# Tail of the router pipeline: early expert-tile row gathers moved into freed weight and input staging buffers, with list loads and engine order rearranged to match

A Trainium2 kernel in raw Bass, reviewed for correctness before it was run.

## The reference

~~~python
import numpy as np
import jax
import jax.numpy as jnp
def _softmax(x, axis=-1):
    return jax.nn.softmax(x, axis=axis)
def _gelu(x):
    return jax.nn.gelu(x, approximate=True)
def _silu(x):
    return jax.nn.silu(x)
def _sigmoid(x):
    return jax.nn.sigmoid(x)
def _layernorm(x, axis=-1, eps=1e-05):
    m = jnp.mean(x, axis=axis, keepdims=True)
    v = jnp.var(x, axis=axis, keepdims=True)
    return (x - m) / jnp.sqrt(v + eps)
def _scatter_add(tgt, idx, src, axis=0):
    return tgt.at[idx].add(src)
def _segment_sum(src, seg, n):
    return jax.ops.segment_sum(src, seg, n)
kernel_name = 'mk_flamingo_gated_d1_seqx_r4_30bc59'
def setup_inputs(seed: int=0):
    np.random.seed(seed)
    _w = jnp.asarray
    def _rec_inputs():
        import jax
        import jax.numpy as jnp
        _rk = jax.random.key(seed)
        x = -0.000125 + 0.9999 * jax.random.normal(jax.random.fold_in(_rk, 1), (32, 112, 512), jnp.float32)
        _lenS = 112 - jax.random.randint(jax.random.fold_in(_rk, 7), (32,), 0, max(1, 112 // 4) + 1, jnp.int32)
        _lenS2 = 375 - jax.random.randint(jax.random.fold_in(_rk, 8), (32,), 0, max(1, 375 // 4) + 1, jnp.int32)
        _ctx_2048P = jax.random.normal(jax.random.fold_in(_rk, 11), (32, 16, 512), jnp.float32)
        _ctx_2048c = jax.random.dirichlet(jax.random.fold_in(_rk, 511), 0.3 * jnp.ones((16,), jnp.float32), (32, 375))
        _ctx_2048t = jnp.einsum('bsk,bkd->bsd', _ctx_2048c, _ctx_2048P)
        _ctx_2048t = _ctx_2048t * jax.lax.rsqrt(jnp.mean(jnp.square(_ctx_2048t)) + 1e-12) * 0.953939
        ctx_2048 = -0.000514642 + 1.00011 * (_ctx_2048t + 0.3 * jax.random.normal(jax.random.fold_in(_rk, 611), (32, 375, 512), jnp.float32))
        _validS = jnp.arange(112)[None, :] < _lenS[:, None]
        _validS2 = jnp.arange(375)[None, :] < _lenS2[:, None]
        _causal = jnp.tril(jnp.ones((112, 112), dtype=bool))
        mask_BxS2_bk0 = jnp.logical_not(jnp.broadcast_to(_validS2[:, :], (32, 375)))
        _g = jax.random.normal(jax.random.fold_in(_rk, 9001), (2, 1), jnp.float32)
        _g = jnp.sign(_g) * jnp.maximum(jnp.abs(_g), 1.0) + (_g == 0) * 1.0
        g_xattn = _g[0]
        g_ffn = _g[1]
        return (x, ctx_2048, mask_BxS2_bk0, g_xattn, g_ffn)
    x, ctx_2048, mask_BxS2_bk0, g_xattn, g_ffn = _rec_inputs()
    def _L0_xattn_setup():
        import jax, jax.numpy as jnp
        import numpy as np
        key = jax.random.key(seed)
        k1, k2, k3 = jax.random.split(key, 3)
        B, S, D, M = (8, 512, 512, 128)
        hidden_states = jax.random.normal(k1, (B, S, D), dtype=jnp.float32)
        memory_tokens = jax.random.normal(k2, (B, M, D), dtype=jnp.float32)
        memory_mask = jax.random.randint(k3, (B, M), 0, 2).astype(jnp.bool_)
        return {'hidden_states': hidden_states, 'memory_tokens': memory_tokens, 'memory_mask': memory_mask}
    _L0_xattn_all = _L0_xattn_setup()
    _L0_xattn_in = {k: v for k, v in _L0_xattn_all.items() if k in ()}
    del _L0_xattn_all
    def _L0_ffn_setup():
        import jax, jax.numpy as jnp
        import numpy as np
        B, S, H, E = (4, 512, 512, 8)
        key = jax.random.key(seed)
        k1, k2, k3 = jax.random.split(key, 3)
        x = jax.random.normal(k1, (B, S, H), dtype=jnp.float32)
        Wg = jax.random.normal(k2, (H, E), dtype=jnp.float32) * 0.02
        W = jax.random.normal(k3, (E, H, H), dtype=jnp.float32) * 0.02
        b = jnp.zeros((E, H), dtype=jnp.float32)
        return {'x': x, 'Wg': Wg, 'W': W, 'b': b}
    _L0_ffn_all = _L0_ffn_setup()
    _L0_ffn_in = {k: v for k, v in _L0_ffn_all.items() if k in ('Wg', 'W', 'b')}
    del _L0_ffn_all
    return {'x': x, 'ctx_2048': ctx_2048, 'mask_BxS2_bk0': mask_BxS2_bk0, 'g_xattn': g_xattn, 'g_ffn': g_ffn, 'L0_ffn_Wg': _L0_ffn_in['Wg'], 'L0_ffn_W': _L0_ffn_in['W'], 'L0_ffn_b': _L0_ffn_in['b']}
def reference(x, ctx_2048, mask_BxS2_bk0, g_xattn, g_ffn, L0_ffn_Wg, L0_ffn_W, L0_ffn_b):
    import jax
    import jax.numpy as jnp
    def _L0_xattn_ref(hidden_states, memory_tokens, memory_mask):
        import jax, jax.numpy as jnp
        import numpy as np
        B, S, D = hidden_states.shape
        scale = 1.0 / jnp.sqrt(jnp.asarray(D, hidden_states.dtype))
        scores = jnp.einsum('bsd,bmd->bsm', hidden_states, memory_tokens) * scale
        neg_inf = jnp.asarray(-1e+30, scores.dtype)
        scores = jnp.where(memory_mask[:, None, :], scores, neg_inf)
        attn = jax.nn.softmax(scores, axis=-1)
        readout = jnp.einsum('bsm,bmd->bsd', attn, memory_tokens)
        valid_b = jnp.any(memory_mask, axis=-1)
        out = jnp.where(valid_b[:, None, None], readout, jnp.zeros_like(readout))
        return out
    def _L0_ffn_ref(x, Wg, W, b):
        import jax, jax.numpy as jnp
        import numpy as np
        B, S, H, E = (4, 512, 512, 8)
        logits = jnp.einsum('bsh,he->bse', x, Wg)
        probs = jax.nn.softmax(logits, axis=-1)
        idx = jnp.argmax(probs, axis=-1)
        onehot = jax.nn.one_hot(idx, E, dtype=x.dtype)
        combine = onehot * probs
        y = jnp.einsum('bsh,ehd->bsed', x, W) + b
        out = jnp.einsum('bsed,bse->bsd', y, combine)
        return out
    x = x + jnp.tanh(g_xattn[0]) * _L0_xattn_ref(_layernorm(x, axis=-1), ctx_2048, mask_BxS2_bk0)
    x = x + jnp.tanh(g_ffn[0]) * _L0_ffn_ref(_layernorm(x, axis=-1), L0_ffn_Wg, L0_ffn_W, L0_ffn_b)
    return x
_drawn_inputs = setup_inputs
def setup_inputs(seed=0):
    import zlib
    import numpy as np
    out = dict(_drawn_inputs(seed))
    spreads = {'L0_ffn_b': (0.0, 0.409)}
    factors = {}
    for name, (base, spread) in spreads.items():
        noise = np.random.default_rng([zlib.crc32(name.encode()), seed]).standard_normal(out[name].shape)
        drawn = base * np.exp(spread * noise) if base else spread * noise
        out[name] = jnp.asarray(drawn.astype(out[name].dtype))
    for name, factor in factors.items():
        out[name] = (out[name] * factor).astype(out[name].dtype)
    return out
~~~

## The kernel before

This version passed the check below.

Parts that the change does not touch are left out, as marked.

~~~python
from contextlib import ExitStack
import concourse.bass as bass
from concourse import mybir
F32 = mybir.dt.float32
F32R = mybir.dt.float32r
BF16 = mybir.dt.bfloat16
I32 = mybir.dt.int32
U32 = mybir.dt.uint32
U8 = mybir.dt.uint8
ALU = mybir.AluOpType
ACT = mybir.ActivationFunctionType
AX = mybir.AxisListType
P = 128
EPS = 1e-5
MASKED = -float(2**104)
TURN = 4
class Stage:
    def __init__(self, eng, name, shift):
        self.eng, self.reg = eng, eng.alloc_register(name)
        eng.reg_mov(self.reg, TURN + shift + 1)
    def number(self, j):
        return j.at + 1 if j.turn is None else self.eng.snap(self.reg)
# ... lines 23 to 25 left out
class Count:
    def __init__(self, at, turn=None):
        self.at, self.turn = at, turn
    def plus(self, n):
# ... lines 30 to 46 left out
def loop_end(last):
    return (last - 4) // TURN * TURN
def run(eng, first, last, body, loop_from=TURN, loop_to=None):
    loop_to = loop_end(last) if loop_to is None else loop_to
    for n in range(first, loop_from):
# ... lines 52 to 57 left out
def build(nc, x, ctx, mask, small, w_exp, b_exp, out):
    B, S, D = x.shape
    M = ctx.shape[1]
    E = b_exp.shape[0]
    N = B * S
    KC = D // P
    MC = 3
    MP = M // MC
    MAIN = MP // 16 * 16
    ME = M + M % 2
    SE, MG = S + E, ME + E
    QUAD = S // 32 * 32
    HALF = D // 2
    KS = KC - 1
    SCALE = 1.0 / float(D) ** 0.5
    REGION = 4096
    TILES = (N + E * (P - 1)) // P
    TAIL = loop_end(B - 4)
    SNAP = TAIL - 2
    EARLY = -(-(SNAP * S - E * (P - 1)) // P) // TURN * TURN
    NO_TOKEN = N
    LIST = E * REGION + P
    FILL = 64
    WARM, WARM_MORE = 40, 6
# ... lines 82 to 84 left out
    mid = nc.dram_tensor("mid_rows", (N + 1, D), F32, kind="Internal").ap()
    lst = nc.dram_tensor("token_list", (LIST, 4), F32, kind="Internal").ap()
    with ExitStack() as stack:
        def sb(name, shape, dt=F32):
            return stack.enter_context(nc.sbuf_tensor(name, shape, dt))
        def ps(name):
            return stack.enter_context(nc.psum_tensor(name, [P, 512], F32))
        def sem(name):
            return stack.enter_context(nc.semaphore(name))
# ... lines 94 to 170 left out
        left = sb("left", [1, E])
        jump = sb("jump", [1, E])
        first_row = sb("first_row", [1, 1])
        past = sb("past", [1, TILES - EARLY, E])
        past_jump = sb("past_jump", [1, TILES - EARLY, E])
        t_exp = sb("t_exp", [1, TILES - EARLY])
        t_jump = sb("t_jump", [1, TILES - EARLY])
        t_base = sb("t_base", [1, TILES - EARLY])
        tile_base = sb("tile_base", [1, TILES], I32)
        tile_expert = sb("tile_expert", [1, TILES], I32)
        li = sb("li", [P, TILES, 4])
        take = sb("take", [P, 4], U32)
        put = sb("put", [P, 4], U32)
        rows, biases, res = x_sb, ctx_sb[:, 0:E, E:], ctx_sb[:, E:E + 4, E:]
        rn = sb("rn", [P, 2, D])
        rnT_hi, rnT_lo = (part[:, :, :].rearrange("p k m -> p (k m)")[:, 0:2 * D].rearrange("p (a d) -> p a d", a=2)
                          for part in (ctxT_hi, ctxT_lo))
        ctx_banks = [ps("ctx_ps0"), ps("ctx_ps1")]
        score_ps = [ps("score_ps0"), ps("score_ps1")]
        read_both = stack.enter_context(nc.psum_tensor("read_both", [P, 1024], F32))
        read_a, read_b = read_both[0:S, 512 - HALF - E:512], read_both[0:S, 512:512 + HALF]
        read_ps, pg_ps = read_both[0:S, 512 - HALF:512 + HALF], read_both[0:S, 512 - HALF - E:512 - HALF]
        prob_ps = ps("prob_ps")
        xT_ps = prob_ps
        small_ps = ps("small_ps")
        rank_ps = small_ps[0:S, P + E:P + 2 * E]
        valid_ps = read_both[:, 0:B]
        warm_ps = score_ps[1][:, 0:P]
        wg_sum_ps = small_ps[:, 320:320 + E]
        count_ps = prob_ps[0:1, KC * S:KC * S + E]
        row_ps = ctx_banks
        def ctx_ps(j, k):
            if j.turn is None and j.at == 0 and k >= 2:
                return read_both[:, (k - 2) * 512:(k - 1) * 512]
            return ctx_banks[k % 2]
        y_ps = score_ps
        def chunks(j):
            return slice(MC * j.slot(4), MC * j.slot(4) + MC)
        small_ld, b_ld, mask_ld = sem("small_ld"), sem("b_ld"), sem("mask_ld")
        w_ld = [sem(f"w_ld{i}") for i in range(2)]
        w_hi_ok, w_lo_ok = sem("w_hi_ok"), sem("w_lo_ok")
        x_ld = [sem(f"x_ld{i}") for i in range(4)]
        ctx_ld = [sem(f"ctx_ld{i}") for i in range(4)]
# ... lines 214 to 246 left out
        CONSTS = 14
# ... lines 248 to 281 left out
        def _(sp):
            def load(j):
                sp.dma_start(x_sb[0:S, j.slot(4), :], x_rows[bass.ds(j.times(S), S), :]).then_inc(x_ld[j.slot(4)], 16)
                rows_of = ctx[bass.ds(j.times(1), 1), :, :].rearrange("o (p c) d -> p (o c) d", c=MC)
                sp.dma_start(ctx_sb[0:MAIN, chunks(j), :], rows_of[0:MAIN, :, :]).then_inc(ctx_ld[j.slot(4)], 16)
                sp.dma_start(ctx_sb[MAIN:MP, chunks(j), :], rows_of[MAIN:MP, :, :]).then_inc(ctx_ld[j.slot(4)], 16)
            def load_w(w):
                sp.dma_start(w_raw[:, w.slot(2), :], w_exp[bass.ds(w.times(P), P), :]).then_inc(w_ld[w.slot(2)], 16)
            load(Count(0))
            sp.wait_ge(st1_ok, 1)
# ... lines 292 to 306 left out
            def next_w(i):
                sp.wait_ge(w_lo_ok, i.times(1, 1))
                load_w(i.plus(2))
            def keep(i):
                sp.wait_ge(x2_ok, i.times(1, 1))
                sp.dma_start(mid[bass.ds(i.times(S), S), :], x2[:, i.slot(2), :]).then_inc(mid_st[i.slot(2)], 16)
            def batch(i):
                next_w(i)
                keep(i)
                load(i.plus(4))
            run(sp, 0, B - 5, batch, loop_to=TAIL)
            def load_list(t):
                base = sp.value_load(tile_base[0:1, bass.ds(t.times(1), 1)], min_val=0, max_val=LIST - P)
                if t.at_least(4):
                    sp.wait_ge(take_ok, t.times(1, -3))
                sp.dma_start(li[:, bass.ds(t.times(1), 1), :].rearrange("p o c -> p (o c)"), lst[bass.ds(base, P), :]
                             ).then_inc(list_ld[t.slot(4)], 16)
            for s in range(4):
                sp.wait_ge(list_st[s], 16 * ((SNAP - s + 3) // 4))
            sp.wait_ge(early_map_ok, 2)
            for t in range(4):
                load_list(Count(t))
            batch(Count(B - 5))
            def load_bias(e):
                sp.dma_start(biases[:, e, :], b_exp[e:e + 1, :].to_broadcast([P, D])).then_inc(b_ld, 16)
            next_w(Count(B - 4))
            keep(Count(B - 4))
            next_w(Count(B - 3))
            sp.wait_ge(read_mm, B - 3)
            for e in range(0, MC):
                load_bias(e)
            keep(Count(B - 3))
            sp.wait_ge(read_mm, B - 2)
            for e in range(MC, 2 * MC):
                load_bias(e)
            keep(Count(B - 2))
            sp.wait_ge(read_mm, B - 1)
            for e in range(2 * MC, E):
                load_bias(e)
            keep(Count(B - 1))
            for t in range(4, EARLY):
                load_list(Count(t))
            for s in range(2):
                sp.wait_ge(mid_st[s], 16 * (B // 2))
            for s in range(4):
                sp.wait_ge(list_st[s], 16 * (B // 4))
            sp.wait_ge(late_map_ok, 2)
            run(sp, EARLY, TILES, load_list, loop_from=EARLY)
            for s in range(4):
                sp.wait_ge(out_st[s], 16 * ((TILES - s + 3) // 4))
        @block.gpsimd
        def _(pool):
            pool.memset(ones_bf[:, :], 1.0).then_inc(const, 1)
            pool.memset(ident[:, :], 0.0).then_inc(ident_ok, 1)
            pool.memset(mask_add[:, :], 0.0).then_inc(mask_clear, 1)
            pool.wait_ge(ident_ok, 1)
# ... lines 363 to 379 left out
            def split(w):
                pool.tensor_tensor(w_lo[:, bass.ds(w.times(D), D)], w_raw[:, w.slot(2), :],
                                   w_hi[:, bass.ds(w.times(D), D)].bitcast(F32), ALU.subtract).then_inc(w_lo_ok, 1)
            def stats1(j):
                a = j.slot(2)
                if j.at_least(2):
                    pool.wait_ge(xn_ok, j.times(1, -1))
                pool.wait_ge(mv1_ok, j.times(1, 1))
                pool.tensor_tensor(ve1[:, a, 0:1], mv1[:, a, 1:2], eps[0:S, :], ALU.add).then_inc(ve1_ok, 1)
                pool.tensor_tensor(ve1[:, a, 1:2], mv1[:, a, 0:1], minus[0:S, :], ALU.mult).then_inc(ve1_ok, 1)
                pool.wait_ge(ve1_ok, j.times(2, 1))
                pool.tensor_tensor(ln1[:, a, 0:1], ve1[:, a, 0:1], half[0:S, :], ALU.pow).then_inc(rs1_ok, 1)
                pool.wait_ge(ve1_ok, j.times(2, 2))
                pool.wait_ge(rs1_ok, j.times(1, 1))
                pool.tensor_tensor(ln1[:, a, 1:2], ve1[:, a, 1:2], ln1[:, a, 0:1], ALU.mult).then_inc(nm1_ok, 1)
                if j.at_least(4):
                    pool.wait_ge(lgx_ok, j.times(1, -3))
                pool.tensor_tensor(std1[:, j.slot(4), :], ve1[:, a, 0:1], ln1[:, a, 0:1], ALU.mult).then_inc(std_ok, 1)
            def name(j):
                b = j.slot(4)
                if j.at_least(4):
                    pool.wait_ge(list_st[b], j.rounds(4) * 16)
                pool.tensor_copy(pay[:, b, 0:1], token_ids[0:S, bass.ds(j.times(1), 1)]).then_inc(id_ok, 1)
            def stats2(j):
                a, b = j.slot(2), j.slot(4)
                w = j.plus(1 if j.turn is not None or j.at < B - 2 else 2)
                pool.wait_ge(mv2_ok, j.times(1, 1))
                pool.tensor_tensor(ve2[:, a, 0:1], mv2[:, a, 1:2], eps[0:S, :], ALU.add).then_inc(ve2_ok, 1)
                pool.tensor_tensor(ve2[:, a, 1:2], mv2[:, a, 0:1], minus[0:S, :], ALU.mult).then_inc(ve2_ok, 1)
                if w.within(B):
                    pool.wait_ge(w_ld[w.slot(2)], w.rounds(2) * 16 + 16)
# ... lines 411 to 414 left out
                pool.wait_ge(rs2_ok, j.times(1, 1))
                pool.tensor_tensor(pay[:, b, 3:4], ve2[:, a, 1:2], pay[:, b, 2:3], ALU.mult).then_inc(nm2_ok, 1)
                if w.within(B):
                    split(w)
            def file(j):
# ... lines 420 to 423 left out
                filing.begin(j)
                pool.indirect_dma_start(lst, bass.IndirectOffsetOnAxis(pos[:, j.slot(4):j.slot(4) + 1], 0),
                                        pay[:, j.slot(4), :], None).then_inc(list_st[j.slot(4)], 16)
            def router_constants():
# ... lines 428 to 434 left out
                          allow_small_or_imprecise_dtypes=True).then_inc(const, 1)
                pool.wait_ge(const, 9)
                pool.affine_select(out=acc[:, :], in_=acc_f[:, :], compare_op=ALU.is_ge, fill=0.0, base=-(P - 1),
                                   pattern=[[0, E]], channel_multiplier=1).then_inc(acc_ok, 1)
                pool.affine_select(out=upto[:, :, :], in_=ones[0:1, 0:E * E].rearrange("o (f e) -> o f e", e=E),
                                   compare_op=ALU.is_ge, fill=0.0, base=0,
                                   pattern=[[1, E], [-1, E]], channel_multiplier=0).then_inc(const, 1)
                pool.iota(tile_no[:, :, :], [[1, TILES - EARLY], [0, E]], base=0, channel_multiplier=0,
                          allow_small_or_imprecise_dtypes=True).then_inc(const, 1)
                pool.iota(tile_row[:, :], [[P, TILES - EARLY]], base=0, channel_multiplier=0,
                          allow_small_or_imprecise_dtypes=True).then_inc(const, 1)
                pool.memset(done[:, :], 0.0).then_inc(const, 1)
                pool.memset(cum_cut[:, 0:1], 0.0).then_inc(const, 1)
            def batch(i):
                at = i.at if i.turn is None else 0
                if B - 3 <= at <= B:
                    gather(Count(at - (B - 3)))
                if i.plus(-1).within(B):
                    stats2(i.plus(-1))
                elif i.within(B):
                    pool.wait_ge(w_ld[i.slot(2)], 16)
                    pool.wait_ge(w_hi_ok, 1)
                    split(i)
                if at == B - 2:
                    pool.wait_ge(w_ld[1], 16 * (B // 2))
                    pool.wait_ge(w_hi_ok, B)
                    split(Count(B - 1))
                if at in (B, B + 1):
                    tile(Count(at - B))
                if i.plus(-2).within(B):
                    if i.plus(-2).at == 0 and i.turn is None:
                        pool.wait_ge(fill_st, 32)
                    file(i.plus(-2))
                if i.within(B):
                    name(i)
                if i.plus(3).within(B):
                    stats1(i.plus(3))
                if at == -3:
                    router_constants()
            def gather(t):
                b = t.slot(4)
                now = gathering.number(t)
                if t.at_least(4):
                    pool.wait_ge(y_ok, now - 4)
                elif t.at == 0:
                    for s in range(2):
                        pool.wait_ge(mid_st[s], 16 * (SNAP // 2))
                if not t.at_least(4):
                    pool.wait_ge(x2_ok, B - 3 + t.at)
                pool.wait_ge(take_ok, now)
                gathering.begin(t)
                source = mid[0:SNAP * S, :] if t.turn is None and t.at < 2 * TURN else mid
                pool.indirect_dma_start(rows[:, b, :], None, source,
                                        bass.IndirectOffsetOnAxis(take[:, b:b + 1], 0)).then_inc(row_ld[b], 16)
            def scatter(t):
                b = t.slot(4)
                now = scattering.number(t)
                pool.wait_ge(put_ok, now)
                pool.wait_ge(y_ok, now)
                scattering.begin(t)
                pool.indirect_dma_start(out, bass.IndirectOffsetOnAxis(put[:, b:b + 1], 0), res[:, b, :], None,
                                        bounds_check=N - 1, oob_is_err=False).then_inc(out_st[b], 16)
            def tile(i):
                if i.plus(4).within(TILES):
                    gather(i.plus(4))
                if i.within(TILES):
                    scatter(i)
            run(pool, -3, B + 2, batch, loop_to=TAIL)
            pool.wait_ge(zero_st, 16)
            for s in range(2):
                pool.wait_ge(mid_st[s], 16 * (B // 2))
            run(pool, 2, TILES, tile)
        @block.scalar
        def _(act):
            act.dma_start(small_sb[:, :], small).then_inc(small_ld, 16)
            act.dma_start(mask_u8[:, :], mask).then_inc(mask_ld, 16)
            act.wait_ge(small_ld, 16)
            act.activation(gate_th[:, :], gate_in[:, :], ACT.Tanh).then_inc(th_ok, 1)
            def ctx_part(j, k):
                act.wait_ge(ctxT_mm, j.times(4, k + 1))
                if k == 0 and j.at_least(1):
                    act.wait_ge(score_mm, j.times(1))
                if k < KS:
                    act.activation(ctxT_hi[:, k, 0:M], ctx_ps(j, k)[:, 0:M], ACT.Copy).then_inc(ctxT_hi_ok, 1)
                else:
                    act.activation(ctxT_full[:, 0:M], ctx_ps(j, k)[:, 0:M], ACT.Copy).then_inc(ctxT_full_ok, 1)
            def normal(t):
                act.wait_ge(row_ld[t.slot(4)], t.rounds(4) * 16 + 16)
                if t.at_least(2):
                    act.wait_ge(rnT_mm, t.times(1, -1))
                act.activation(rn[:, t.slot(2), :], rows[:, t.slot(4), :], ACT.Identity,
                               bias=li[:, bass.ds(t.times(1), 1), 3:4].rearrange("p o c -> p (o c)"),
                               scale=li[:, bass.ds(t.times(1), 1), 2:3].rearrange("p o c -> p (o c)")).then_inc(rn_ok, 1)
            def tile(t):
                turned_rows(t)
                if t.plus(1).within(TILES):
                    normal(t.plus(1))
            def turned_rows(t):
                act.wait_ge(rnT_mm, t.times(1, 1))
                if t.at_least(2):
                    act.wait_ge(y_mm, t.times(1, -1))
                else:
                    act.wait_ge(score_mm, B)
                act.activation(rnT_hi[:, t.slot(2), :], row_ps[t.slot(2)][:, :], ACT.Copy).then_inc(rnT_hi_ok, 1)
            def weights(j):
                a = j.slot(2)
# ... lines 541 to 580 left out
            def expert_high(w):
                act.activation(w_hi[:, bass.ds(w.times(D), D)], w_raw[:, w.slot(2), :], ACT.Copy).then_inc(w_hi_ok, 1)
            def batch(i):
                at = i.at if i.turn is None else 0
                ahead, soon = i.plus(1), i.plus(2)
                if soon.within(B):
# ... lines 587 to 591 left out
                if soon.within(B):
# ... lines 593 to 595 left out
                    ctx_part(soon, 2)
                if ahead.within(B) and at != -1:
                    act.wait_ge(w_ld[ahead.slot(2)], ahead.rounds(2) * 16 + 16)
                if soon.within(B):
# ... lines 600 to 605 left out
                    expert_high(ahead)
                    if at != -1:
                        weights(ahead)
            run(act, -2, B - 2, batch, loop_to=TAIL)
            normal(Count(0))
            choice_weights(Count(B - 4))
            turned_weights(Count(B - 2))
            act.wait_ge(w_ld[1], 16 * (B // 2))
            expert_high(Count(B - 1))
            router_rows(Count(B - 1))
            weights(Count(B - 1))
            turned_rows(Count(0))
            choice_weights(Count(B - 3))
            turned_weights(Count(B - 1))
            normal(Count(1))
            turned_rows(Count(1))
            choice_weights(Count(B - 2))
            normal(Count(2))
            turned_rows(Count(2))
            choice_weights(Count(B - 1))
            normal(Count(3))
            run(act, 3, TILES, tile)
        @block.vector
        def _(dve):
            aggregating1 = Stage(dve, "aggregating1", 3)
            aggregating2 = Stage(dve, "aggregating2", -1)
            def stats1(j):
                a = j.slot(2)
                dve.wait_ge(x_ld[j.slot(4)], j.rounds(4) * 16 + 16)
                dve.bn_stats(st1[:, a, :], x_sb[0:S, j.slot(4), :]).then_inc(st1_ok, 1)
            def aggregate1(j):
                a = j.slot(2)
                now = aggregating1.number(j)
# ... lines 639 to 643 left out
            def sum_router():
                dve.wait_ge(small_ld, 16)
                dve.tensor_reduce(wg_part[:, :], wg_sb[:, :, :].rearrange("p k e -> p e k"), AX.X, ALU.add).then_inc(wg_part_ok, 1)
            def mask_rows():
                dve.wait_ge(mask_ld, 16)
                dve.wait_ge(mask_clear, 1)
                dve.tensor_scalar(mask_add[0:B, :].rearrange("b (c p) -> b c p", c=MC),
                                  mask_u8[:, :].rearrange("b (p c) -> b c p", c=MC), -1.0, -MASKED, ALU.add, ALU.mult
                                  ).then_inc(mask_ok, 1)
                dve.tensor_reduce(any_valid[:, :], mask_u8[:, :], AX.X, ALU.max).then_inc(mask_ok, 1)
            def mark_valid():
                dve.wait_ge(ident_ok, 2)
                dve.tensor_copy(ident_bf[:, :], ident[:, :]).then_inc(select_ok, 1)
                dve.wait_ge(mask_ok, 2)
                dve.tensor_scalar(any_diag[:, :], ident[0:B, 0:B], any_valid[:, :], None, ALU.mult).then_inc(any_ok, 1)
            def which_valid():
                dve.wait_ge(valid_mm, 1)
                dve.wait_ge(th_ok, 1)
                dve.tensor_scalar(gv[:, :], valid_ps, gate_th[:, 0:1], None, ALU.mult).then_inc(gv_ok, 1)
            def center_router():
                dve.wait_ge(wg_mm, 1)
                dve.scalar_tensor_tensor(wg_mid[:, :, :], wg_sum_ps.rearrange("p (o e) -> p o e", o=1).to_broadcast([P, KC, E]),
                                         -1.0 / D, wg_sb[:, :, :], ALU.mult, ALU.add).then_inc(wg_ok, 1)
                dve.wait_ge(wg_ok, 1)
                dve.tensor_copy(xnT_hi[:, :, S:SE], wg_mid[:, 0:KS, :]).then_inc(wg_ok, 1)
# ... lines 669 to 680 left out
            def residual(j):
# ... lines 682 to 686 left out
                dve.scalar_tensor_tensor(x2[:, a, :], read_ps, rscale[:, a:a + 1], x_sb[0:S, j.slot(4), :],
                                         ALU.mult, ALU.add).then_inc(x2_ok, 1)
            def x_logits(j):
                dve.wait_ge(std_ok, j.times(1, 1))
# ... lines 691 to 697 left out
            def stats2(j):
                dve.wait_ge(x2_ok, j.times(1, 1))
                dve.bn_stats(st2[:, j.slot(2), :], x2[:, j.slot(2), :]).then_inc(st2_ok, 1)
            def aggregate2(j):
# ... lines 702 to 727 left out
            def place(j):
                a, b = j.slot(2), j.slot(4)
                dve.wait_ge(rank_mm, j.times(1, 1))
                dve.tensor_tensor(posm[:, :], rank_ps, hot[:, a, :], ALU.mult).then_inc(posm_ok, 1)
                dve.tensor_tensor(acc[0:S, :], acc[0:S, :], hot[:, a, :], ALU.add).then_inc(acc_ok, 1)
                dve.wait_ge(lsum_ok, j.times(1, 1))
                dve.reciprocal(linv[:, :], lsum[:, a:a + 1]).then_inc(linv_ok, 1)
                dve.wait_ge(posm_ok, j.times(1, 1))
                dve.tensor_reduce(pos_f[:, :], posm[:, :], AX.X, ALU.add).then_inc(posf_ok, 1)
                dve.wait_ge(id_ok, j.times(1, 1))
                dve.wait_ge(linv_ok, j.times(1, 1))
                dve.tensor_scalar(pay[:, b, 1:2], linv[:, :], gate_th[0:S, 1:2], None, ALU.mult
                                  ).then_inc(scale_ok, 1)
                dve.wait_ge(posf_ok, j.times(1, 1))
                dve.tensor_copy(pos[:, b:b + 1], pos_f[:, :]).then_inc(pos_ok, 1)
            def take_rows(t):
                dve.wait_ge(list_ld[t.slot(4)], t.rounds(4) * 16 + 16)
                if t.at_least(4):
                    dve.wait_ge(row_ld[t.slot(4)], t.rounds(4) * 16)
                dve.tensor_copy(take[:, t.slot(4):t.slot(4) + 1],
                                li[:, bass.ds(t.times(1), 1), 0:1].rearrange("p o c -> p (o c)")).then_inc(take_ok, 1)
            def tile(i):
                if i.plus(4).within(TILES):
                    take_rows(i.plus(4))
                low_rows(i.plus(1))
                finish(i)
# ... lines 754 to 757 left out
                        dve.wait_ge(y_mm, t.times(1, -1))
                    dve.wait_ge(rnT_hi_ok, t.times(1, 1))
                    dve.tensor_tensor(rnT_lo[:, t.slot(2), :], row_ps[t.slot(2)][:, :],
                                      rnT_hi[:, t.slot(2), :].bitcast(F32), ALU.subtract).then_inc(rnT_ok, 1)
            def finish(t):
                if t.within(TILES):
                    b = t.slot(4)
                    if t.at_least(4):
                        dve.wait_ge(out_st[b], t.rounds(4) * 16)
                    dve.tensor_copy(put[:, b:b + 1], li[:, bass.ds(t.times(1), 1), 0:1].rearrange("p o c -> p (o c)")
                                    ).then_inc(put_ok, 1)
                    if t.turn is None and t.at == 0:
                        dve.wait_ge(b_ld, 16 * E)
                        dve.wait_ge(early_map_ok, 2)
                    expert = dve.value_load(tile_expert[0:1, bass.ds(t.times(1), 1)], min_val=0, max_val=E - 1)
                    dve.scalar_tensor_tensor(rows[:, b, :], biases[:, bass.ds(expert, 1), :].rearrange("p o d -> p (o d)"),
                                             li[:, bass.ds(t.times(1), 1), 1:2].rearrange("p o c -> p (o c)"),
                                             rows[:, b, :], ALU.mult, ALU.add).then_inc(base_ok, 1)
                    dve.wait_ge(base_ok, t.times(1, 1))
                    dve.wait_ge(y_mm, t.times(1, 1))
                    dve.scalar_tensor_tensor(res[:, b, :], y_ps[t.slot(2)][:, :],
                                             li[:, bass.ds(t.times(1), 1), 1:2].rearrange("p o c -> p (o c)"),
                                             rows[:, b, :], ALU.mult, ALU.add).then_inc(y_ok, 1)
            early_steps, late_steps = [0], [0]
            def early_step(ins):
                early_steps[0] += 1
                ins.then_inc(early_map_step, 1)
                dve.wait_ge(early_map_step, early_steps[0])
            def late_step(ins):
                late_steps[0] += 1
                ins.then_inc(late_map_step, 1)
                dve.wait_ge(late_map_step, late_steps[0])
            def read_counts(late):
                dve.wait_ge(count_mm, late + 1)
                dve.wait_ge(prT_ok, 2 * (B if late else TAIL + 1))
                dve.tensor_scalar(cnt_i[:, :], count_ps, float(P - 1) if late else 0.0, None, ALU.add
                                  ).then_inc(count_ok, 1)
                dve.wait_ge(count_ok, 2 * late + 1)
                dve.tensor_scalar(til_i[:, :], cnt_i[:, :], 7, None, ALU.arith_shift_right).then_inc(count_ok, 1)
            def batch_and_tiles(i):
                at = i.at if i.turn is None else 0
                batch(i)
                if at == TAIL:
                    dve.wait_ge(count_ok, 2)
                    make_map(dve, early_step, early_map_ok, 0, 1)
                if at in (TAIL + 1, TAIL + 2):
                    for part in (2, 3) if at == TAIL + 1 else (4, 5):
                        make_map(dve, early_step, early_map_ok, 0, part)
                if at == B - 4:
                    for t in range(4):
                        take_rows(Count(t))
            def low_part(j, k):
                dve.wait_ge(ctxT_hi_ok, j.times(KS, k + 1))
# ... lines 811 to 817 left out
            def exp_bias(j):
                a = j.slot(2)
                dve.wait_ge(max_ok, j.times(1, 1))
                if j.at_least(2):
                    dve.wait_ge(pr_ok, j.times(1, -1))
                dve.tensor_scalar(nbias[:, a:a + 1], nmax[:, a:a + 1], SCALE, None, ALU.mult).then_inc(nbias_ok, 1)
            def batch(i):
                at = i.at if i.turn is None else 0
# ... lines 826 to 882 left out
            def gated_inverse(j):
                a = j.slot(2)
                dve.wait_ge(rinv_ok, j.times(1, 1))
                dve.tensor_tensor(rscale[:, a:a + 1], rinv[:, a:a + 1], gv[0:S, bass.ds(j.times(1), 1)], ALU.mult
                                  ).then_inc(rscale_ok, 1)
            def choose_now(j):
# ... lines 889 to 891 left out
                dve.wait_ge(xnT_hi_ok, j.times(1, 1))
                dve.tensor_tensor(xnT_lo[:, :, 0:S], xT_ps[:, 0:KS * S].rearrange("p (k s) -> p k s", k=KS),
                                  xnT_hi[:, :, 0:S].bitcast(F32), ALU.subtract).then_inc(xnT_ok, 1)
                dve.tensor_copy(xnT_full[:, 0:S], xT_ps[:, KS * S:KC * S]).then_inc(xnT_full_ok, 1)
            run(dve, -3, B - 1, batch_and_tiles, loop_to=TAIL)
            choose_now(Count(B - 3))
            residual(Count(B - 2))
            logits(Count(B - 2))
            low_rows(Count(0))
            choose_now(Count(B - 2))
            stats2(Count(B - 2))
            inverse(Count(B - 1))
            aggregate2(Count(B - 2))
            gated_inverse(Count(B - 1))
            place(Count(B - 3))
            residual(Count(B - 1))
            logits(Count(B - 1))
            low_rows(Count(1))
            choose_now(Count(B - 1))
            stats2(Count(B - 1))
            aggregate2(Count(B - 1))
            take_rows(Count(4))
            finish(Count(0))
            low_rows(Count(2))
            place(Count(B - 2))
            take_rows(Count(5))
            finish(Count(1))
            low_rows(Count(3))
            place(Count(B - 1))
            take_rows(Count(6))
            finish(Count(2))
            for n in range(3, 2 * TURN):
                tile(Count(n))
                if n == 3:
                    read_counts(1)
                    dve.wait_ge(count_ok, 4)
                    dve.wait_ge(early_map_ok, 3)
                for part in ((1,), (2,), (3, 4), (5,), ())[n - 3]:
                    make_map(dve, late_step, late_map_ok, 1, part)
            dve.wait_ge(late_map_ok, 2)
            run(dve, 2 * TURN, TILES, tile, loop_from=2 * TURN)
        @block.tensor
        def _(pe):
            def ctx_turn(j, k):
                if k == 0:
                    pe.wait_ge(ctx_ld[j.slot(4)], j.rounds(4) * 32 + 32)
                if j.at_least(1):
                    if k >= 2:
                        pe.wait_ge(ctxT_ok, j.times(KS, k - 1))
                    elif k == 1:
                        pe.wait_ge(ctxT_full_ok, j.times(1))
                    else:
                        pe.wait_ge(ctxT_ok, j.times(KS))
                for c in range(MC):
# ... lines 946 to 987 left out
            def read_out(j, c):
                a = j.slot(2)
                if c == 0:
                    pe.wait_ge(prT_ok, j.times(2, 2))
                    if j.at_least(1):
                        pe.wait_ge(x2_ok, j.times(1))
                        pe.wait_ge(lg_ok, j.times(1))
                    else:
# ... lines 996 to 999 left out
                if c == MC - 1:
                    last.then_inc(read_mm, 1)
            def expert_of(t):
                return pe.value_load(tile_expert[0:1, bass.ds(t.times(1), 1)], min_val=0, max_val=E - 1)
            def tile(i):
                expert = expert_of(i) if i.within(TILES) else None
                turn_rows(i.plus(1))
                products(i, expert)
            def turn_rows(t):
                if t.within(TILES):
# ... lines 1010 to 1015 left out
                    last.then_inc(rnT_mm, 1)
            def products(t, expert):
                if t.within(TILES):
                    a = t.slot(2)
                    pe.wait_ge(rnT_ok, t.times(1, 1))
                    if t.at_least(2):
                        pe.wait_ge(y_ok, t.times(1, -1))
                    for k in range(KC):
                        chunk = bass.ds(expert * (KC * D) + k * D, D)
# ... lines 1025 to 1074 left out
            for n in range(WARM):
                pe.matmul(warm_ps, ones_bf[:, :], ones_bf[:, :], start=True, stop=True)
            router_sum()
            for n in range(WARM_MORE):
                pe.matmul(warm_ps, ones_bf[:, :], ones_bf[:, :], start=True, stop=True)
            pe.wait_ge(ident_ok, 2)
            for n in range(-2, 0):
                batch(Count(n))
            valid_sum()
            run(pe, 0, B - 2, batch, loop_to=TAIL)
            scores(Count(B - 1))
            turn_weights(Count(B - 2))
            turn_rows(Count(0))
            ranks(Count(B - 4))
            readout(Count(B - 2))
            turn_weights(Count(B - 1))
            ranks(Count(B - 3))
            pe.wait_ge(early_map_ok, 2)
            experts = [expert_of(Count(t)) for t in range(3)]
            readout(Count(B - 1))
            turn_rows(Count(1))
            pe.wait_ge(w_lo_ok, B)
            products(Count(0), experts[0])
            ranks(Count(B - 2))
            turn_rows(Count(2))
            products(Count(1), experts[1])
            turn_rows(Count(3))
            products(Count(2), experts[2])
            ranks(Count(B - 1))
            tile(Count(3))
            pe.wait_ge(acc_ok, B + 1)
            count()
            for t in range(4, 2 * TURN):
                tile(Count(t))
            pe.wait_ge(late_map_ok, 2)
            run(pe, 2 * TURN, TILES, tile, loop_from=2 * TURN)
_INS = ["x", "ctx_2048", "mask_BxS2_bk0", "small", "L0_ffn_W", "L0_ffn_b"]
def kernel(**inputs):
# ... lines 1113 to 1122 left out
    for name in _INS:
# ... lines 1124 to 1130 left out
        args.append(nc.dram_tensor(f"in_{name}", a.shape, _mybir.dt.from_np(a.dtype), kind="ExternalInput").ap())
    b, s, d = inputs["x"].shape
    out = nc.dram_tensor("out_rows", (b * s, d), _mybir.dt.float32, kind="ExternalOutput").ap()
    build(nc, *args, out)
    r = _run(nc, [arrays], core_ids=[0])
    return r.results[0]["out_rows"].reshape(b, s, d)
~~~

## The change

The change starts the row gathers of the first expert tiles earlier, while the last attention batches are still running. Tiles 2, 3, 6 and 7 go into the two `w_raw` slots once the last expert weights are split, and tiles 4 and 5 go into `x_sb` slots 2 and 3. `row_home` gives each tile's buffer to the gather, the normalisation and the finishing step. List loads, `take_rows`, `normal(Count(2))` and the tensor engine's expert loads move earlier, so that six gathers instead of five can be issued before the first scatter.

~~~diff
--- before.py
+++ after.py
@@ -182,8 +182,12 @@
         take = sb("take", [P, 4], U32)
         put = sb("put", [P, 4], U32)
         rows, biases, res = x_sb, ctx_sb[:, 0:E, E:], ctx_sb[:, E:E + 4, E:]
         rn = sb("rn", [P, 2, D])
+        rows_at = {2: w_raw[:, 0, :], 3: w_raw[:, 1, :], 4: x_sb[:, 2, :], 5: x_sb[:, 3, :],
+                   6: w_raw[:, 0, :], 7: w_raw[:, 1, :]}
+        def row_home(t):
+            return rows_at[t.at] if t.turn is None and t.at in rows_at else rows[:, t.slot(4), :]
         rnT_hi, rnT_lo = (part[:, :, :].rearrange("p k m -> p (k m)")[:, 0:2 * D].rearrange("p (a d) -> p a d", a=2)
                           for part in (ctxT_hi, ctxT_lo))
         ctx_banks = [ps("ctx_ps0"), ps("ctx_ps1")]
         score_ps = [ps("score_ps0"), ps("score_ps1")]
@@ -331,8 +335,10 @@
                 sp.dma_start(biases[:, e, :], b_exp[e:e + 1, :].to_broadcast([P, D])).then_inc(b_ld, 16)
             next_w(Count(B - 4))
             keep(Count(B - 4))
             next_w(Count(B - 3))
+            for t in range(4, 2 * TURN):
+                load_list(Count(t))
             sp.wait_ge(read_mm, B - 3)
             for e in range(0, MC):
                 load_bias(e)
             keep(Count(B - 3))
@@ -343,9 +349,9 @@
             sp.wait_ge(read_mm, B - 1)
             for e in range(2 * MC, E):
                 load_bias(e)
             keep(Count(B - 1))
-            for t in range(4, EARLY):
+            for t in range(2 * TURN, EARLY):
                 load_list(Count(t))
             for s in range(2):
                 sp.wait_ge(mid_st[s], 16 * (B // 2))
             for s in range(4):
@@ -446,10 +452,12 @@
                 pool.memset(done[:, :], 0.0).then_inc(const, 1)
                 pool.memset(cum_cut[:, 0:1], 0.0).then_inc(const, 1)
             def batch(i):
                 at = i.at if i.turn is None else 0
-                if B - 3 <= at <= B:
+                if at in (B - 3, B - 2):
                     gather(Count(at - (B - 3)))
+                if B - 2 <= at <= B:
+                    gather(Count(at - (B - 4)))
                 if i.plus(-1).within(B):
                     stats2(i.plus(-1))
                 elif i.within(B):
                     pool.wait_ge(w_ld[i.slot(2)], 16)
@@ -458,10 +466,12 @@
                 if at == B - 2:
                     pool.wait_ge(w_ld[1], 16 * (B // 2))
                     pool.wait_ge(w_hi_ok, B)
                     split(Count(B - 1))
+                if at == B:
+                    gather(Count(5))
                 if at in (B, B + 1):
-                    tile(Count(at - B))
+                    scatter(Count(at - B))
                 if i.plus(-2).within(B):
                     if i.plus(-2).at == 0 and i.turn is None:
                         pool.wait_ge(fill_st, 32)
                     file(i.plus(-2))
@@ -473,19 +483,21 @@
                     router_constants()
             def gather(t):
                 b = t.slot(4)
                 now = gathering.number(t)
-                if t.at_least(4):
+                if t.at_least(6):
                     pool.wait_ge(y_ok, now - 4)
-                elif t.at == 0:
+                elif t.at in (2, 3):
+                    pool.wait_ge(w_lo_ok, B - 3 + t.at)
+                else:
+                    pool.wait_ge(x2_ok, B - 3 + (t.at if t.at < 2 else t.at - 2))
+                if t.turn is None and t.at == 0:
                     for s in range(2):
                         pool.wait_ge(mid_st[s], 16 * (SNAP // 2))
-                if not t.at_least(4):
-                    pool.wait_ge(x2_ok, B - 3 + t.at)
                 pool.wait_ge(take_ok, now)
                 gathering.begin(t)
                 source = mid[0:SNAP * S, :] if t.turn is None and t.at < 2 * TURN else mid
-                pool.indirect_dma_start(rows[:, b, :], None, source,
+                pool.indirect_dma_start(row_home(t), None, source,
                                         bass.IndirectOffsetOnAxis(take[:, b:b + 1], 0)).then_inc(row_ld[b], 16)
             def scatter(t):
                 b = t.slot(4)
                 now = scattering.number(t)
@@ -521,9 +533,9 @@
             def normal(t):
                 act.wait_ge(row_ld[t.slot(4)], t.rounds(4) * 16 + 16)
                 if t.at_least(2):
                     act.wait_ge(rnT_mm, t.times(1, -1))
-                act.activation(rn[:, t.slot(2), :], rows[:, t.slot(4), :], ACT.Identity,
+                act.activation(rn[:, t.slot(2), :], row_home(t), ACT.Identity,
                                bias=li[:, bass.ds(t.times(1), 1), 3:4].rearrange("p o c -> p (o c)"),
                                scale=li[:, bass.ds(t.times(1), 1), 2:3].rearrange("p o c -> p (o c)")).then_inc(rn_ok, 1)
             def tile(t):
                 turned_rows(t)
@@ -617,11 +629,11 @@
             turned_rows(Count(0))
             choice_weights(Count(B - 3))
             turned_weights(Count(B - 1))
             normal(Count(1))
+            normal(Count(2))
             turned_rows(Count(1))
             choice_weights(Count(B - 2))
-            normal(Count(2))
             turned_rows(Count(2))
             choice_weights(Count(B - 1))
             normal(Count(3))
             run(act, 3, TILES, tile)
@@ -769,16 +781,16 @@
                     if t.turn is None and t.at == 0:
                         dve.wait_ge(b_ld, 16 * E)
                         dve.wait_ge(early_map_ok, 2)
                     expert = dve.value_load(tile_expert[0:1, bass.ds(t.times(1), 1)], min_val=0, max_val=E - 1)
-                    dve.scalar_tensor_tensor(rows[:, b, :], biases[:, bass.ds(expert, 1), :].rearrange("p o d -> p (o d)"),
+                    dve.scalar_tensor_tensor(row_home(t), biases[:, bass.ds(expert, 1), :].rearrange("p o d -> p (o d)"),
                                              li[:, bass.ds(t.times(1), 1), 1:2].rearrange("p o c -> p (o c)"),
-                                             rows[:, b, :], ALU.mult, ALU.add).then_inc(base_ok, 1)
+                                             row_home(t), ALU.mult, ALU.add).then_inc(base_ok, 1)
                     dve.wait_ge(base_ok, t.times(1, 1))
                     dve.wait_ge(y_mm, t.times(1, 1))
                     dve.scalar_tensor_tensor(res[:, b, :], y_ps[t.slot(2)][:, :],
                                              li[:, bass.ds(t.times(1), 1), 1:2].rearrange("p o c -> p (o c)"),
-                                             rows[:, b, :], ALU.mult, ALU.add).then_inc(y_ok, 1)
+                                             row_home(t), ALU.mult, ALU.add).then_inc(y_ok, 1)
             early_steps, late_steps = [0], [0]
             def early_step(ins):
                 early_steps[0] += 1
                 ins.then_inc(early_map_step, 1)
@@ -903,19 +915,19 @@
             inverse(Count(B - 1))
             aggregate2(Count(B - 2))
             gated_inverse(Count(B - 1))
             place(Count(B - 3))
+            take_rows(Count(4))
+            take_rows(Count(5))
             residual(Count(B - 1))
             logits(Count(B - 1))
             low_rows(Count(1))
             choose_now(Count(B - 1))
             stats2(Count(B - 1))
             aggregate2(Count(B - 1))
-            take_rows(Count(4))
             finish(Count(0))
             low_rows(Count(2))
             place(Count(B - 2))
-            take_rows(Count(5))
             finish(Count(1))
             low_rows(Count(3))
             place(Count(B - 1))
             take_rows(Count(6))
@@ -1086,12 +1098,12 @@
             turn_weights(Count(B - 2))
             turn_rows(Count(0))
             ranks(Count(B - 4))
             readout(Count(B - 2))
+            pe.wait_ge(early_map_ok, 2)
+            experts = [expert_of(Count(t)) for t in range(3)]
             turn_weights(Count(B - 1))
             ranks(Count(B - 3))
-            pe.wait_ge(early_map_ok, 2)
-            experts = [expert_of(Count(t)) for t in range(3)]
             readout(Count(B - 1))
             turn_rows(Count(1))
             pe.wait_ge(w_lo_ok, B)
             products(Count(0), experts[0])
~~~

## The check

The check is the build for the chip, then a run in the instruction-level simulator with its race detector on. The run must end, and the outputs must be finite and agree with the reference within bounds. The ways it can end:

A. it passes
B. a data race: two accesses to the same memory (SBUF, PSUM or DRAM) that nothing orders, a PSUM bank conflict among them
C. a semaphore race: a wait that different increments can meet, or an increment or clear that is not ordered with a wait and can change what the wait sees
D. deadlock or hang: instructions wait on each other for ever, whether the build finds the cycle, the simulator stops, or the run times out
E. NaN or inf turns up in an output or on the way
F. wrong values: finite, but they differ from the reference by more than the check allows
G. a read of memory that was never written or still holds another tile's data, or an access out of bounds
H. the build refuses the kernel: no space, an operand or instruction that the hardware rules do not allow, or a check of the builder such as low-precision accumulation
I. the chip stops the program with an error

## The review, before the run

Sizes: B=32, S=112, TILES=35, TAIL=24, SNAP=22, EARLY=12. On Pool, `run(pool, -3, B + 2, batch, loop_to=TAIL)` unrolls batches 24 to 33, so `at` is the real batch number in the changed places.

**Most doubtful: the new wait on `w_lo_ok`.** `w_lo_ok` is raised only by `split`, which runs on Pool, one increment per weight chunk.
- Batch 0 does `split(0)` through the `elif`. Batch i then runs `stats2(i-1)`, whose `w = j.plus(1 ...)` gives `split(i)` as long as j < B-2 = 30.
- After batch 29 the count is therefore 30.
- In batch 30, `stats2(29)` does `split(30)` and `if at == B - 2` does `split(Count(B - 1))`. Only then does the count reach 32.
- The new lines at the top of `batch`, ahead of `stats2`, are `if B - 2 <= at <= B: gather(Count(at - (B - 4)))`. At batch 30 this is `gather(Count(2))`.
- That gather takes `elif t.at in (2, 3): pool.wait_ge(w_lo_ok, B - 3 + t.at)`, which waits for 31.

The 31st increment is `split(30)`, which stands later in the same in-order Pool stream. Pool waits for itself. The threshold is right for the buffer: `w_raw` slot 0 last holds chunk 30, so 31 is the correct count. The call stands before the work it waits for. `gather(3)` in batch 31 wants 32 and would have been fine, since both last splits are in batch 30.

No visible instruction outside `split` raises `w_lo_ok`. The tensor engine's `pe.wait_ge(w_lo_ok, B)` agrees with exactly 32 splits. With Pool stopped, `stats2(29)`, `file(28)` and the later list stores never happen. The tensor engine cannot pass `w_lo_ok` B, and SP cannot pass the final `list_st` waits.

**Second fault, behind the first.** `row_home` uses the table only when `t.turn is None`.
- Vector unrolls tiles to 7 (`loop_from=2 * TURN`), and Pool unrolls gathers to 7.
- Scalar keeps `run(act, 3, TILES, tile)` with `loop_from=TURN`. Its `normal(5)`, `normal(6)` and `normal(7)` run inside the loop and read `rows` slots 1, 2 and 3.
- The gathers put those tiles in `x_sb[:, 3]`, `w_raw[:, 0]` and `w_raw[:, 1]`.

That would give wrong rows or an unordered access, but execution does not get that far.

**Checked and found safe:**
- Gathers 0 and 1 keep their `x2_ok` thresholds of 29 and 30. Gathers 4 and 5 wait for 31 and 32, which free `x_sb` slots 2 and 3.
- From `gather(6)`, `y_ok >= now - 4` covers reuse. Tile 6 follows tile 2 in `w_raw` 0, tile 7 follows tile 3, tile 10 follows tile 4 in `x_sb` 2, and tile 11 follows tile 5 in `x_sb` 3.
- Gather order is 0 to 5, then 6 from `tile(2)`, with no gap or repeat. Scatters 0 and 1 are still issued.
- SP's earlier `load_list(4..7)` needs `take_ok` 1 to 4, supplied by vector's `take_rows(0..3)` in batch 28. The early map is already waited for. `load_w(31)` is issued before these loads, so `w_ld[1]` is not held back.
- `take_rows(4)` and `take_rows(5)` wait for `row_ld` 16, so the `take` columns are not overwritten under gathers 0 and 1.
- Moving `expert_of` earlier on the tensor engine keeps `early_map_ok >= 2` in front of it.
- The new destinations are `[P, D]`. The `w_raw` declaration is not shown, but `split` uses it unbitcast beside a `bitcast(F32)`, which points to F32. Nothing here looks refusable at build.
- No new PSUM use and no changed arithmetic.

The place that deserves the least trust is the `gather(Count(2))` call at batch B-2 and its `w_lo_ok` wait.

Chances: A 2%, B 2%, C 1%, D 91%, E 0.5%, F 2%, G 0.5%, H 0.7%, I 0.3%.

Forecast: D

## The result

The version deadlocked.

~~~text
DeadlockException: Deadlock detected!
simulate(): machine quiescent with 9 timeline(s) still parked — deadlock:
  core 0 I-1310: parked on SemWait { wait: SyncWait { sync_type: semaphore, id: 106, ant_name: Some("w_lo_ok"), wait_mode: sem_ge_imm, wait_value: Some(31), wait_reg: None }, receive_overhead_ns: 8 }
  core 0 I-2169: parked on DeviceAcquire { device: Engine { engine: Activation, component: WAIT_STAGE }, role: OTHER, parts: DeviceParts { mask: 65535, mode: 0 } }
  core 0 I-2169: parked on SemWait { wait: SyncWait { sync_type: semaphore, id: 176, ant_name: Some("rs2_ok"), wait_mode: sem_ge_imm, wait_value: Some(30), wait_reg: None }, receive_overhead_ns: 8 }
  core 0 I-2171: parked on DeviceAcquire { device: Engine { engine: Activation, component: WAIT_STAGE }, role: OTHER, parts: DeviceParts { mask: 65535, mode: 0 } }
  core 0 I-3417: parked on SemWait { wait: SyncWait { sync_type: semaphore, id: 187, ant_name: Some("lsum_ok"), wait_mode: sem_ge_imm, wait_value: Some(30), wait_reg: None }, receive_overhead_ns: 7 }
  core 0 I-3419: parked on DeviceAcquire { device: Engine { engine: DVE, component: WAIT_STAGE }, role: OTHER, parts: DeviceParts { mask: 65535, mode: 0 } }
  core 0 I-3421: parked on DeviceAcquire { device: Engine { engine: DVE, component: WAIT_STAGE }, role: OTHER, parts: DeviceParts { mask: 65535, mode: 0 } }
  core 0 I-430: parked on SemWait { wait: SyncWait { sync_type: semaphore, id: 172, ant_name: Some("x2_ok"), wait_mode: sem_ge_imm, wait_value: Some(32), wait_reg: None }, receive_overhead_ns: 0 }
  core 0 I-5196: parked on SemWait { wait: SyncWait { sync_type: semaphore, id: 168, ant_name: Some("prT_ok"), wait_mode: sem_ge_imm, wait_value: Some(64), wait_reg: None }, receive_overhead_ns: 12 }
  Core 0: PL waits for an instruction of its own.
  The program has branches, so an instruction said to be still to come may never run.
  Core 0: PL is stuck at I-1310 (EventSemaphore, just before kernel.py:499): w_lo_ok (Sem106) is 30 and must be >= 31. PL I-1324 (TensorTensor, kernel.py:387) would add 1, but comes 9 instructions after this wait, on the same engine; 1 more instruction would add to it.
  Core 0: PE is stuck at I-5196 (EventSemaphore, just before kernel.py:1010): prT_ok (Sem168) is 62 and must be >= 64. ACT I-2172 (Activation, kernel.py:572) would add 1, but comes 2 instructions after I-2169, where ACT is stuck; 1 more instruction would add to it.
[cut]
~~~

## The repair

A later version passed the same check. Against the failing version:

~~~diff
--- before.py
+++ after.py
@@ -449,30 +449,31 @@
                           allow_small_or_imprecise_dtypes=True).then_inc(const, 1)
                 pool.iota(tile_row[:, :], [[P, TILES - EARLY]], base=0, channel_multiplier=0,
                           allow_small_or_imprecise_dtypes=True).then_inc(const, 1)
                 pool.memset(done[:, :], 0.0).then_inc(const, 1)
                 pool.memset(cum_cut[:, 0:1], 0.0).then_inc(const, 1)
             def batch(i):
                 at = i.at if i.turn is None else 0
                 if at in (B - 3, B - 2):
                     gather(Count(at - (B - 3)))
-                if B - 2 <= at <= B:
+                if at in (B - 1, B):
                     gather(Count(at - (B - 4)))
                 if i.plus(-1).within(B):
                     stats2(i.plus(-1))
                 elif i.within(B):
                     pool.wait_ge(w_ld[i.slot(2)], 16)
                     pool.wait_ge(w_hi_ok, 1)
                     split(i)
                 if at == B - 2:
                     pool.wait_ge(w_ld[1], 16 * (B // 2))
                     pool.wait_ge(w_hi_ok, B)
                     split(Count(B - 1))
+                    gather(Count(2))
                 if at == B:
                     gather(Count(5))
                 if at in (B, B + 1):
                     scatter(Count(at - B))
                 if i.plus(-2).within(B):
                     if i.plus(-2).at == 0 and i.turn is None:
                         pool.wait_ge(fill_st, 32)
                     file(i.plus(-2))
                 if i.within(B):
@@ -628,21 +629,22 @@
             weights(Count(B - 1))
             turned_rows(Count(0))
             choice_weights(Count(B - 3))
             turned_weights(Count(B - 1))
             normal(Count(1))
             normal(Count(2))
             turned_rows(Count(1))
             choice_weights(Count(B - 2))
             turned_rows(Count(2))
+            act.wait_ge(lsum_ok, B - 1)
             choice_weights(Count(B - 1))
             normal(Count(3))
-            run(act, 3, TILES, tile)
+            run(act, 3, TILES, tile, loop_from=2 * TURN)
         @block.vector
         def _(dve):
             aggregating1 = Stage(dve, "aggregating1", 3)
             aggregating2 = Stage(dve, "aggregating2", -1)
             def stats1(j):
                 a = j.slot(2)
                 dve.wait_ge(x_ld[j.slot(4)], j.rounds(4) * 16 + 16)
                 dve.bn_stats(st1[:, a, :], x_sb[0:S, j.slot(4), :]).then_inc(st1_ok, 1)
             def aggregate1(j):
~~~

## Which parts matter

Each of these was run through the same check:

- only the part of the repair at lines 458 to 458 (from `if B - 2 <= at <= B:`) of the failing version: deadlocked, as before
- only the part of the repair at lines 470 to 470 (from `if at == B:`) of the failing version: deadlocked, as before
- only the part of the repair at lines 637 to 639 (from `choice_weights(Count(B - 1))`) of the failing version: deadlocked, as before
- the repair without its part at lines 458 to 458 (from `if B - 2 <= at <= B:`) of the failing version: deadlocked, as before
- the repair without its part at lines 470 to 470 (from `if at == B:`) of the failing version: deadlocked, as before
- the repair without its part at lines 637 to 639 (from `choice_weights(Count(B - 1))`) of the failing version: failed with a data race ("RaceCondition: Single-core race (core 0) / WRITE(lexp) without proper synchronization with prior op WRITE(lexp) which is Activation instruction #391, but this WRITE is only synchronized with Activation instructions through #390. / Prior Instruction I-2184 : ACT Activation wait:S[rs2_ok]>=31 out=[dt.float32@lexp_set:[[8, 112], [1, 8]], dt.float32@lsum_set:[[2, 112], [1, 1]]] in=[dt.float32@lsh_set:[[16, 112], [1, 8]], 0, dt.float32@pay_set+10:[[16, 112], [1, 1]], 0] func=ActivationFunctionType.Exp  update:S[lsum_ok]++1")

## Why

**The fault.** Pool waits on a semaphore that only a later instruction of its own stream can raise. Two sets of lines cause it. In `batch`, ahead of `stats2`, the change puts:

`if B - 2 <= at <= B:` / `gather(Count(at - (B - 4)))`

In `gather` it puts `elif t.at in (2, 3):` / `pool.wait_ge(w_lo_ok, B - 3 + t.at)`.

**The count (B = 32).** `w_lo_ok` rises by one for each `split`, which runs on Pool.
- Batch 0 runs `split(0)` through the `elif`.
- Each batch i from 1 to 29 runs `stats2(i-1)`, whose `w = j.plus(1 ...)` leads to `split(i)`. After batch 29 the count is 30.
- Batch 30 begins with `gather(Count(1))`, then `gather(Count(2))`, which asks for 32 - 3 + 2 = 31.
- The 31st increment is `split(30)` inside `stats2(29)`, later in the same batch. The 32nd is `split(Count(B - 1))` after it.

In code order the waiter comes first and the holder second, on one in-order engine. The tool prints this: `w_lo_ok (Sem106) is 30 and must be >= 31`, with the `TensorTensor` that would add 1 coming `9 instructions after this wait, on the same engine`.

**The other parked engines follow from it.** ACT is parked on `rs2_ok` 30, the count that the unreached `stats2(29)` also waits for; the line that raises it is left out, but it fits that `stats2`. ACT's next `prT_ok` increment stands behind that point, so PE stops at 62 of 64. The wait for `lsum_ok` 30 fits vector's `place(Count(29))`. The wait for `x2_ok` 32 fits SP's `keep(Count(31))`, since vector's `residual(Count(B - 1))` comes after that `place`.

**What cures it.** Two parts of the repair act together:
- `if at in (B - 1, B):` takes `gather(Count(2))` off the top of batch 30.
- The new `gather(Count(2))` after `split(Count(B - 1))` puts it behind both splits.

The threshold of 31 stays, so `w_raw` slot 0 is still protected until chunk 30 is split. This is a cure, not a silenced check. The runs agree: each part alone deadlocks, and the repair without either deadlocks. By the code there are two mechanisms, though the messages of those runs are not printed. Adding the later call alone leaves the first wait in place. Removing the early call alone leaves tile 2 with no gather. ACT's `normal(2)` then waits for `row_ld[2]` 16, whose next increment would be that of `gather(6)`, and `gather(6)` asks for `y_ok` 3, which needs tile 2 finished.

**What is separate.** The scalar part at lines 637 to 639 has nothing to do with the deadlock. With the Pool parts but without it, the run gets as far as a race between two ACT writes of `lexp`. The prior write has `wait:S[rs2_ok]>=31` and `update:S[lsum_ok]++1`, so `act.wait_ge(lsum_ok, B - 1)` (31) fits it.

The change probably opened that race by moving `normal(Count(2))` ahead of `choice_weights(Count(B - 2))`. Before, `turned_rows(Count(2))` waited for a transpose that presumably needed `normal(2)`, issued after that `choice_weights`. The bodies of `choice_weights` and `turn_rows` are left out, so this is inference, not run.

The same part also sets `loop_from=2 * TURN`. By the code it makes ACT read tiles 5 to 7 from the buffers the gathers filled, because `row_home` uses its table only when `t.turn is None`. No run separates that line from the `lsum_ok` wait, so its own effect is not run.

The earlier list loads, `take_rows`, the tensor engine's expert loads and the table of homes stay, as the change made them, in the later version that passed.

## On a chip

It would hang on a chip as well: Pool's stream would stand at a wait whose only remaining increments lie behind it. This rests on the code and the tool's count, and on the Trainium skill's overview page, which gives each engine its own instruction stream and program counter; its page "Debugging Trainium Hangs" lists unsatisfiable semaphore waits as a cause of hangs. It was not run on a chip.

## The review in hindsight

The review was right, and the deciding step was counting `split` calls up to the point where the new gather stands: "After batch 29 the count is therefore 30", against a wait for 31 placed ahead of `stats2`. It checked the position of the increment in Pool's stream as well as the threshold, and noted that the threshold itself was correct. The tool confirms both numbers and the order.

Its second fault, the scalar loop that starts at `TURN` while the table covers tiles up to 7, matches a line of the repair. No run isolates that line.

One gap remains. The diff moves `normal(Count(2))` ahead of `choice_weights(Count(B - 2))` on the scalar engine, and the review did not examine that move. The repair without its scalar part raced on `lexp`, with two writes, apparently those of two `choice_weights` calls, not ordered. Since the body of `choice_weights` is left out, the race itself could not be worked out from the print. The move could have been listed as a changed order left open.

## What to carry to other kernels

When a wait is added to a call that runs on the same engine as the increments, count the increments that stand before the call in that engine's own stream; a correct threshold does not help if the last increment comes later. Moving the call, together with its wait, behind the producer kept the protection here, whereas deleting the early call without adding a later one still deadlocked here. After one fault is found in a reordered tail, go on reading: the repair of this hang alone met a race on another engine, where two writes of one buffer lacked an ordering wait.
